# A change to a kernel

A Trainium2 kernel in raw Bass. Each change is traced through the code before it is run; then its result is given, and at the end why.

## The inputs

From the reference program:

~~~python
kernel_name = 'mk_gnn_preln_d4_gnn_r8_78c9fd'
~~~

The reference program's inputs, by name, type and shape:

~~~text
x: float32 [6250, 64]
src: int32 [206250]
dst: int32 [206250]
edge_type_16: int32 [206250]
edge_type_32: int32 [206250]
edge_weight: float32 [206250]
L1_gnn_beta: float32 [2]
L2_gnn_weight: float32 [16, 64, 64]
L3_gnn_basis: float32 [30, 64, 64]
L3_gnn_coeff: float32 [32, 30]
L3_gnn_self_weight: float32 [64, 64]
L3_gnn_bias: float32 [64]
~~~

## The kernel

This version passes the check below. Parts that the changes do not touch are left out, as marked.

~~~python
import concourse.bass as bass
from concourse import mybir
from contextlib import ExitStack
F32 = mybir.dt.float32
BF16 = mybir.dt.bfloat16
I32 = mybir.dt.int32
ALU = mybir.AluOpType
ACT = mybir.ActivationFunctionType
AX = mybir.AxisListType.X
P = 128
ITEMS = 6
RING = 6
LONG = 12
PART = 3
CREDIT = 16
D = 64
ROW = D + 1
# ... lines 18 to 23 stand in the diff
RANGE = 40.0
class Plan:
    def __init__(self, nodes, edges, rel_a, rel_b, bases):
        self.nodes, self.edges = nodes, edges
        self.rel_a, self.rel_b, self.bases = rel_a, rel_b, bases
        self.blocks = -(-nodes // P)
        self.last = nodes - (self.blocks - 1) * P
        self.lanes, self.cols = P, -(-edges // P)
# ... lines 32 to 40 stand in the diff
        slots = self.lanes * self.cols
        most = (slots + self.blocks * (P - 1)) // P
        self.groups = -(-most // ITEMS)
        self.items = self.groups * ITEMS
        self.banks = -(-self.blocks // PER_BANK)
        assert self.blocks == self.banks * PER_BANK and self.banks < 8
        assert all((b * 37) >> 8 == b // PER_BANK for b in range(self.blocks))
        assert self.last < P, "a row behind the last node serves the padding"
class At:
    def __init__(self, rnd, slot, ring=RING):
        self.turn, self.part = rnd, slot // RING
        self.rnd = rnd * (ring // RING) + self.part if ring > RING else rnd
        self.slot = slot % RING
        self.two, self.three = slot % 2, slot % 3
        self.g = rnd * ring + slot
def gnn_program(nc, x, src, dst, type_a, type_b, weight, beta, w_a, basis, coeff, w_self, bias, out):
    pl = Plan(x.shape[0], src.shape[0], w_a.shape[0], coeff.shape[0], basis.shape[0])
    NB, LANES, COLS, NI, NG = pl.blocks, pl.lanes, pl.cols, pl.items, pl.groups
    CH = pl.stage
    FULL = NB - 1 if pl.last < P else NB
    def scratch(name, shape, dt=F32):
        return nc.dram_tensor(name, shape, dt).ap()
# ... lines 63 to 68 left out
    FULL_TURNS = NI // P
    locals_ = scratch("locals_", ((FULL_TURNS + 1) * P * P,), BF16)
    ctx = ExitStack()
    with ctx:
        def sb(name, shape, dt=F32):
            return ctx.enter_context(nc.sbuf_tensor(name, shape, dt))
        def sem(name):
            return ctx.enter_context(nc.semaphore(name))
        WCOLS = (pl.rel_a + pl.rel_b + 1) * D
        ZW = max(8 * COLS, 2 * NB * D + NB * ROW + (RING + 2) * ITEMS * ROW,
# ... lines 79 to 81 left out
        pay_d = sb("pay_d", [P, max(COLS * (FIELDS + 1), 2 * SPAN + CHUNK, NB * ROW + 8 * 512)], I32)
        PC = pl.piece
        weights = sb("weights", [P, max(3 * WCOLS // 2, COLS)])
        pd = sb("pd", [P, max(NI * FIELDS, 2 * D * D)], I32)
# ... lines 86 to 95 stand in the diff
        o = TURNS * (PC * P // 2)
        low_hot = pd[:, 0:o].bitcast(BF16).rearrange("p (s c n) -> p s c n", s=TURNS, c=PC)
        even = PC * 3 * NB + PC * 3 * NB % 2
        parted = pd[:, o:o + TURNS * even // 2].bitcast(BF16).rearrange("p (s m) -> p s m", s=TURNS)
        o += TURNS * even // 2
        assert o + 2 * PC * NB <= NI * FIELDS
        exp_3 = Z[:, COLS:COLS + 3 * COLS // 2].bitcast(BF16).rearrange("p (k c) -> p k c", k=3)
        low_c, high_c = hot_c, bin_c
        item_tmp = Z[:, 6 * COLS:6 * COLS + NI]
        slot_d = sb("slot_d", [P, 2, CH, FIELDS + 1], I32)
        pdi = pd[:, 0:NI * FIELDS].rearrange("p (n f) -> p n f", f=FIELDS)
        pdf = pd[:, 0:NI * FIELDS].bitcast(F32).rearrange("p (n f) -> p n f", f=FIELDS)
# ... lines 108 to 137 left out
        assert o <= NB * ROW and o + 3 * ITEMS * ROW <= NB * (ROW + D)
        stg = pay_d[:, 2 * SPAN:2 * SPAN + 8 * 512].bitcast(F32).rearrange("p (s c) -> p s c", s=8)
        w_f32 = Z[:, 2 * NB * D:2 * NB * D + WCOLS]
        w_parts = weights[:, 0:3 * WCOLS // 2].bitcast(BF16).rearrange("p (k c) -> p k c", k=3)
        WIDE = 512
        CHUNKS = -(-NI // WIDE)
# ... lines 144 to 152 stand in the diff
        zeros_b = sb("zeros_b", [1, 512], BF16)
        neg_big = sb("neg_big", [P, 1])
# ... lines 155 to 165 stand in the diff
        wide = sb("wide", [1, 1], I32)
        guard = sb("guard", [P, 1])
        node_no = sb("node_no", [P, 2])
        cand = sb("cand", [P, P])
        node_max = sb("node_max", [P, P])
        block_max = sb("block_max", [P, 1])
        place_of = Z[0:1, COLS:COLS + NI].bitcast(I32)
# ... lines 173 to 180 stand in the diff
        score = sb("score", [P, 3, ITEMS])
        score_b = sb("score_b", [P, 2, ITEMS], BF16)
        prod = sb("prod", [P, 2, ITEMS, D])
        run = sb("run", [P, RING * ITEMS], BF16)
        rise = sb("rise", [P, 3, ITEMS])
        fall = sb("fall", [P, 2, ITEMS])
        keep = sb("keep", [P, RING, ITEMS])
        reached = hot_t[0:NB, :, :, :].rearrange("p s j n -> p (s j n)")
# ... lines 189 to 197 left out
        ps = ctx.enter_context(nc.psum_tensor("ps", [P, 8, 512], F32))
        pbig, prow, p_max, p_sum = ps[:, 0:4, :], ps[:, 4:6, :], ps[:, 6, :], ps[:, 7, :]
# ... lines 200 to 206 left out
        p_row = prow[:, :, 0:ITEMS * D].rearrange("p s (j f) -> p s j f", j=ITEMS)
        p_items = p_sum
        high_hot = pbig.rearrange("p (s a) c -> p s (a c)", s=2)[:, :, 0:PC * NB].rearrange("p s (c b) -> p s c b", c=PC)
        iota_ps = ps[:, 6, 0:P]
        node_sums = ps[:, 0:pl.banks, :].rearrange("p a c -> p (a c)")
        sums_7 = ps[:, 0:pl.banks, 0:PER_BANK * ROW].rearrange("p a (b f) -> p a b f", f=ROW)
        block_ps = pbig.rearrange("p a c -> p (a c)")
        def banked(a, width, bank):
# ... lines 215 to 227 stand in the diff
        staged = [sem("staged0"), sem("staged1")]
        scattered = [sem("scattered0"), sem("scattered1")]
        scatters_started = sem("scatters_started")
        bins_loaded_d = sem("bins_loaded_d")
        x_cleared, x_loaded = sem("x_cleared"), sem("x_loaded")
        extremes_made, extremes_turned, wide_made, guard_spread = sem("extremes_made"), sem("extremes_turned"), sem("wide_made"), sem("guard_spread")
# ... lines 234 to 239 left out
        dve_step = sem("dve_step")
# ... lines 241 to 253 left out
        gathered = [sem(f"gathered{s}") for s in range(RING)]
# ... lines 255 to 284 left out
        def run_pass(eng, steps, table=None, wanted=0, count=NG, ring=RING):
# ... lines 286 to 328 left out
            return blocks_of(slot // PER[0]) if k == 1 and slot < 2 * PER[0] else 0
        def copy_piece(eng, copy, k, at, c):
            slot = at.slot * PER[k] + c
# ... lines 332 to 338 stand in the diff
        def table_stores(k):
            return 16 * (1 + k * pl.banks)
        LOCAL_TURNS = -(-(FULL_TURNS + (NI % P > 0)) // 4)
        LOCAL_STORES = 16 * (1 + (NI % P > 0))
        LOADS = [-(-(-(-NG // RING) - s) // 2) for s in range(2)]
        LANE_CUTS = [c for c in ((0, pl.full // 16 * 16), (pl.full // 16 * 16, pl.full)) if c[0] < c[1]]
        EACH = 16 * (len(LANE_CUTS) + (pl.rest > 0))
        block = ctx.enter_context(nc.Block())
        @block.sync
        def _(sp):
            for s in chunk_stored:
                sp.sem_inc(s, 1)
            for s in chunk_kept:
                sp.sem_inc(s, 2)
            whole = pl.full * COLS
            sp.wait_ge(tails_made, 1)
            for to, given, loaded in ((wgt_c, weight, loaded_w), (dst_c, dst, loaded_dst), (src_c, src, loaded_src),
                                      (typ_c, type_a, loaded_types), (typ_b, type_b, loaded_types)):
                laned = given[0:whole].rearrange("(p c) -> p c", c=COLS)
                for start, end in LANE_CUTS:
                    sp.dma_start(to[start:end, :], laned[start:end, :]).then_inc(loaded, 16)
                if pl.rest:
                    sp.dma_start(to[pl.full:P, 0:pl.rest], given[whole:].unsqueeze(0)).then_inc(loaded, 16)
            if pl.rest:
                sp.dma_start(wgt_c[pl.full:P, pl.rest:COLS], weight[0:COLS - pl.rest].unsqueeze(0)).then_inc(loaded_w, 16)
            sp.dma_start(basis_sb, basis.rearrange("b i o -> b (i o)")).then_inc(loaded_basis, 16)
            sp.dma_start(coeff_t[:, :], coeff.rearrange("r b -> b r"), allow_slow_non_contiguous=True).then_inc(loaded_basis, 16)
            sp.dma_start(bias_sb[:, :], bias.unsqueeze(0).to_broadcast([P, D])).then_inc(loaded_small, 16)
            sp.dma_start(beta_sb[:, :], beta.unsqueeze(0).to_broadcast([P, 2])).then_inc(loaded_small, 16)
# ... lines 368 to 370 left out
            sp.dma_start(bins_dst.rearrange("(p n) f -> p (n f)", p=P), pd[:, 0:NI * FIELDS]).then_inc(pads_stored, 16)
            def stage(n, s):
                sp.dma_start(slot_d[0:LANES, s, :, :], payd[:, bass.ds((n * 2 + s) * CH, CH), :]).then_inc(staged[s], 16)
            for part, end in enumerate(pl.ends):
                sp.wait_ge(pay_ready, part + 1)
# ... lines 376 to 379 left out
                with sp.Fori(0, end - first) as t:
                    for s in range(2):
                        sp.wait_ge(scattered[s], (t + first) * (16 * CH))
                        stage(t + first, s)
            for s in range(2):
                sp.wait_ge(scattered[s], pl.stages * 16 * CH)
            sp.wait_ge(out_summed, 1)
            sp.dma_start(pd[:, 0:NI * FIELDS], bins_dst.rearrange("(p n) f -> p (n f)", p=P)).then_inc(bins_loaded_d, 16)
            sp.wait_ge(local_kept, LOCAL_TURNS)
            sp.dma_start(locals_[0:FULL_TURNS * P * P].rearrange("(c n l) -> n c l", n=P, l=P), local_t[:, 0:FULL_TURNS, :]).then_inc(local_stored, 16)
            if NI % P:
                sp.dma_start(locals_[FULL_TURNS * P * P:NI * P].rearrange("(n l) -> n l", l=P),
                             local_t[0:NI % P, FULL_TURNS, :]).then_inc(local_stored, 16)
            sp.wait_ge(local_stored, LOCAL_STORES)
            def chunk(own, c, s, size):
                sp.wait_ge(pen_made, done(own + (c - 1) * RING - 1))
                sp.dma_start(local_row[:, s, 0:size], locals_[bass.ds(c * CHUNK, size)].unsqueeze(0).to_broadcast([P, size])).then_inc(local_loaded[s], 16)
            for k in (1, 2):
                own = p_agnn[k - 1].own
                sp.wait_ge(pen_made, done(own - 1))
                for s in range(2):
                    sp.dma_start(local_row[:, s, :], locals_[s * CHUNK:(s + 1) * CHUNK].unsqueeze(0).to_broadcast([P, CHUNK])).then_inc(local_loaded[s], 16)
                for a, part in enumerate(BANKED):
                    sp.wait_ge(table_made, 1 + (k - 1) * pl.banks + a + 1)
                    sp.dma_start(tables[k].rearrange("(b p) f -> p b f", p=P)[:, part, :], tab[:, part, :]).then_inc(table_stored, 16)
# ... lines 405 to 419 left out
            if FULL < NB:
                sp.dma_start(out[FULL * P:, :], x_sb[0:pl.last, FULL, :]).then_inc(out_stored, 16)
            sp.wait_ge(out_stored, 16 * (1 + (FULL < NB)))
        @block.gpsimd
        def _(pool):
            pool.sem_inc(gathers_started, CREDIT)
# ... lines 426 to 437 left out
            def scatter(n, s):
                pool.wait_ge(staged[s], (n + 1) * 16)
                pool.sem_inc(scatters_started, 1)
                for c in range(CH):
                    nc.gpsimd.indirect_dma_start(
                        bins_dst, bass.IndirectOffsetOnAxis(ap=slot_d[0:LANES, s, c, FIELDS:FIELDS + 1], axis=0),
                        slot_d[0:LANES, s, c, 0:FIELDS], None).then_inc(scattered[s], 16)
# ... lines 445 to 473 left out
        def _(act):
# ... lines 475 to 488 left out
            def work(ps_):
# ... lines 490 to 493 left out
                def penalty(at):
                    act.wait_ge(local_loaded[at.part], 16 * (own // NG * LOADS[at.part] + at.turn + 1))
                    act.wait_ge(spread, done(own + at.g - RING))
                    nc.scalar.activation(pen_t[:, at.slot, :], local_row[:, at.part, at.slot * ITEMS * P:(at.slot + 1) * ITEMS * P],
                                         ACT.Abs, bias=less_lane[:, 0:1], scale=BIG).then_inc(pen_made, 1)
                def narrow_hots(at):
                    act.wait_ge(pen_made, done(own + at.g))
                    act.wait_ge(edge_max, done(own + at.g - RING))
                    nc.scalar.activation(hot_t[:, at.slot, :, :].rearrange("p j e -> p (j e)"), pen_t[:, at.slot, :], ACT.Relu,
                                         bias=ones[:, 0:1], scale=-1.0 / BIG).then_inc(hot_t_made, 1)
                def wide_hots(at):
                    act.wait_ge(dst_rows, done(own + at.g - 2))
                    nc.scalar.activation(hot_32[:, at.two, :, :].rearrange("p j e -> p (j e)"), pen_t[:, at.slot, :], ACT.Relu,
                                         bias=ones[:, 0:1], scale=-1.0 / BIG).then_inc(hot_32_made, 1)
# ... lines 508 to 515 left out
                def factors(at):
                    act.wait_ge(fallen, done(own + at.g))
                    act.wait_ge(added, done(own + at.g - RING))
# ... lines 519 to 523 left out
                steps = []
# ... lines 525 to 532 left out
            def build(k):
                def turned_kept(at):
                    act.wait_ge(blk_turned, done(k * NB + at.g))
                    act.wait_ge(chunk_made[PER[k] - 1], done(CB[k][-1] + at.g - 2))
                    nc.scalar.copy(ht[:, at.slot, :], p_turn[:, at.slot, :]).then_inc(ht_kept, 1)
# ... lines 538 to 542 left out
                for g in range(-1, NB):
# ... lines 544 to 547 left out
                    part = g // PER_BANK + 1
# ... lines 549 to 552 left out
            if FULL < NB:
                act.dma_start(x_sb[0:pl.last, FULL, :], x[FULL * P:, :]).then_inc(x_loaded, 16)
# ... lines 555 to 583 left out
        def _(dve):
            for s in (factor_kept, hot_f_made, hot_f_direct, multiplied, dotted, scored, group_max, max_made, risen,
                      shift_made, msg_made, added, blk_high, blk_less, blk_mid, blk_split, self_added):
                dve.sem_inc(s, CREDIT)
            steps = [0]
            def link(ins):
                steps[0] += 1
                ins.then_inc(dve_step, 1)
                dve.wait_ge(dve_step, steps[0])
            def linked(t, per, k):
                return steps[0] + t * per + k
# ... lines 595 to 600 left out
            if pl.rest:
                v.memset(dst_c[:, pl.rest:COLS], NB * P - 1)
                v.memset(src_c[:, pl.rest:COLS], NB * P - 1)
                v.memset(typ_c[:, pl.rest:COLS], 0)
                v.memset(typ_b[:, pl.rest:COLS], 0)
            v.engine_nop().then_inc(tails_made, 1)
            dve.wait_ge(iota_made, 2)
# ... lines 608 to 613 stand in the diff
            v.memset(ones[:, :], 1.0)
            v.memset(ones_b[:, :], 1.0)
# ... lines 616 to 626 stand in the diff
            link(v.tensor_scalar(wide[:, :], spread_of[:, 2:3], RANGE, None, ALU.is_gt))
            v.engine_nop().then_inc(wide_made, 1)
            dve.wait_ge(guard_spread, 1)
# ... lines 630 to 636 stand in the diff
                skip_runtime_bounds_check_because="the result of a comparison")[1][0]
            with dve.If(is_wide == 1):
                for k, (keys, less) in enumerate(((src_c, out_w), (dst_c, in_w))):
                    v.tensor_copy(key_f, keys)
                    v.tensor_copy(less, wgt_c)
                    v.memset(node_no[:, :], 0.0).then_inc(wide_set, 1)
                    dve.wait_ge(wide_set, k + 1)
                    with dve.Fori(0, NB) as b:
                        turn = k * NB + b
                        with dve.Fori(0, P) as n:
                            i = turn * P + n
                            v.tensor_scalar(tmp_c, key_f, node_no[:, 0:1], -BIG, ALU.not_equal, ALU.mult).then_inc(masked, 1)
                            dve.wait_ge(masked, i + 1)
                            v.tensor_tensor(tmp_c, tmp_c, wgt_c, ALU.add).then_inc(joined, 1)
                            v.tensor_scalar(node_no[:, 0:1], node_no[:, 0:1], 1.0, None, ALU.add).then_inc(numbered, 1)
                            dve.wait_ge(joined, i + 1)
                            dve.wait_ge(numbered, i + 1)
                            v.reduce_max(cand[:, bass.ds(n, 1)], tmp_c, AX).then_inc(reduced, 1)
                            dve.wait_ge(reduced, i + 1)
                        v.engine_nop().then_inc(cand_made, 1)
                        dve.wait_ge(cand_turned, turn + 1)
                        v.reduce_max(block_max[:, :], p_max[:, 0:P], AX).then_inc(block_max_made, 1)
                        dve.wait_ge(block_max_made, turn + 1)
                        dve.wait_ge(node_max_spread, turn + 1)
                        v.tensor_copy(node_max[:, :], p_max[:, 0:P]).then_inc(node_max_kept, 1)
                        dve.wait_ge(node_max_kept, turn + 1)
                        v.tensor_scalar(run_max[:, bass.ds(b, 1)], block_max[:, :], 1.0, None, ALU.mult)
                        with dve.Fori(0, P) as n:
                            i = turn * P + n
                            v.tensor_scalar(tmp_c, key_f, node_no[:, 1:2], node_max[:, bass.ds(n, 1)],
                                            ALU.is_equal, ALU.mult).then_inc(taken, 1)
                            dve.wait_ge(taken, i + 1)
                            v.tensor_scalar(node_no[:, 1:2], node_no[:, 1:2], 1.0, None, ALU.add).then_inc(numbered_2, 1)
                            v.tensor_tensor(less, less, tmp_c, ALU.subtract).then_inc(lessened, 1)
                            dve.wait_ge(numbered_2, i + 1)
                            dve.wait_ge(lessened, i + 1)
# ... lines 673 to 725 stand in the diff
                last = v.tensor_scalar(reached[:, c * WIDE:c * WIDE + n], iota[0:NB, 0:n], first_col[:, c:c + 1], None, ALU.is_ge)
            last.then_inc(reached_made, 1)
            dve.wait_ge(block_made, 1)
            link(v.tensor_copy(item_tmp, block_ps[:, 0:NI]))
            link(v.tensor_tensor(fresh[:, 1:NI], item_tmp[:, 1:NI], item_tmp[:, 0:NI - 1], ALU.not_equal))
            link(v.tensor_scalar(place_of, block_ps[0:1, 0:NI], -1.0, 37.0, ALU.add, ALU.mult))
            link(v.tensor_scalar(place_of, place_of, 8, None, ALU.arith_shift_right))
            link(v.tensor_scalar(place_of, place_of, float(512 - PER_BANK * ROW), float(-ROW), ALU.mult, ALU.add))
            link(v.scalar_tensor_tensor(out=place_of, in0=block_ps[0:1, 0:NI], scalar=float(ROW), in1=place_of,
                                        op0=ALU.mult, op1=ALU.add))
            by_2 = place_of.rearrange("p (n k) -> p n k", k=2)
            v.scalar_tensor_tensor(out=places[0], in0=by_2[:, :, 1], scalar=4096.0, in1=by_2[:, :, 0], op0=ALU.mult, op1=ALU.add)
            v.memset(fresh[:, 0:1], -BIG)
            link(v.tensor_scalar(fresh[:, 1:NI], fresh[:, 1:NI], -BIG, None, ALU.mult))
            v.engine_nop().then_inc(blocks_ready, 1)
# ... lines 741 to 751 left out
            def piece(at):
                cols = bass.ds(at.g * PC, PC)
                dve.wait_ge(piece_used, at.g + 1)
                v.tensor_tensor(high_hot[:, at.two, :, :], iota_ps[:, 0:NB].unsqueeze(1).to_broadcast([P, PC, NB]),
                                high_c[:, cols].unsqueeze(2).to_broadcast([P, PC, NB]), ALU.is_equal).then_inc(high_made, 1)
# ... lines 757 to 759 left out
                v.tensor_tensor(parted[:, at.slot, 0:PC * 3 * NB].rearrange("p (c k b) -> p c k b", c=PC, k=3),
                                high_hot[:, at.two, :, :].unsqueeze(2).to_broadcast([P, PC, 3, NB]),
                                exp_3[:, :, cols].rearrange("p k c -> p c k").unsqueeze(3).to_broadcast([P, PC, 3, NB]),
                                ALU.mult).then_inc(piece_made, 1)
# ... lines 764 to 821 left out
            def work(ps_):
# ... lines 823 to 826 left out
                def one_hots(at):
                    nodes = items(ps_.local, at).unsqueeze(2).to_broadcast([P, ITEMS, P])
                    every = (numbers_2 if ps_.softmax else numbers_7).unsqueeze(1).to_broadcast([P, ITEMS, P])
                    if ps_.softmax:
                        dve.wait_ge(summed, done(e + at.g - 2))
                        v.tensor_tensor(hot_f[:, at.two, :, :], every, nodes, ALU.is_equal).then_inc(hot_f_made, 1)
                    else:
                        dve.wait_ge(summed, done(e + at.g - 3))
                        v.tensor_tensor(hot_d[:, at.three, :, :], every, nodes, ALU.is_equal).then_inc(hot_f_direct, 1)
# ... lines 836 to 873 left out
                def messages(at):
                    if ps_.softmax:
                        dve.wait_ge(exp_made, done(own + at.g))
                        to, factor = msg[:, at.two, :, :], p_exp[:, at.two, :]
                    else:
                        dve.wait_ge(gathered[at.slot], (ps_.gathers(at) + 1) * (16 * ITEMS))
                        dve.wait_ge(summed, done(e + at.g - 3))
                        to, factor = msg_d[:, at.three, :, :], p_factor[:, at.three, :]
# ... lines 882 to 902 left out
                else:
                    dve.wait_ge(table_stored, table_stores(own // NG + 1))
                    steps = [(0, multiply), (0, dot_products), (0, scores), (-1, group_maxima), (-1, new_maxima), (-1, rises),
# ... lines 906 to 911 left out
            def build(k):
# ... lines 913 to 927 left out
                def self_sums(at):
                    dve.wait_ge(self_made, done(at.g))
                    v.tensor_tensor(x_sb[:, at.g, :], x_sb[:, at.g, :], p_sum[:, 0:D], ALU.add).then_inc(self_added, 1)
# ... lines 931 to 957 left out
            v.engine_nop().then_inc(weights_split, 1)
# ... lines 959 to 963 left out
            v.tensor_tensor(tab_0, h_sb[:, :, :], bc(col_a[:, :]), ALU.mult).then_inc(table_made, 1)
            dve.wait_ge(bins_loaded_d, 16)
            for b in range(LOCAL_TURNS):
                dve.wait_ge(local_turned, b + 1)
                whole = min(4, FULL_TURNS - 4 * b)
                last = v.tensor_copy(local_t[:, 4 * b:4 * b + whole, :], p_sum[:, 0:whole * P].rearrange("p (c l) -> p c l", l=P)) if whole else None
                if NI % P and whole < 4:
                    last = v.tensor_copy(local_t[0:NI % P, FULL_TURNS, :], p_sum[0:NI % P, whole * P:(whole + 1) * P])
                last.then_inc(local_kept, 1)
# ... lines 973 to 991 left out
            v.engine_nop().then_inc(units_made, 1)
# ... lines 993 to 1000 left out
            v.engine_nop().then_inc(units_made, 1)
# ... lines 1002 to 1013 left out
            v.tensor_tensor(x_sb[:, :, :], x_sb[:, :, :], sq, ALU.add).then_inc(out_made, 1)
        @block.tensor
        def _(pe):
            for s in (dst_rows, spread, edge_max, summed, blk_turned, self_made, *chunk_made):
                pe.sem_inc(s, CREDIT)
            mm = nc.tensor.matmul
            pe.wait_ge(consts_made, 1)
            pe.wait_ge(extremes_made, 1)
            for k in range(2):
                last = mm(p_max[0:1, k * P:(k + 1) * P], extremes[:, k:k + 1], ident[:, :], start=True, stop=True)
            last.then_inc(extremes_turned, 1)
            pe.wait_ge(wide_made, 1)
            mm(p_max[:, 2 * P:2 * P + 1], ones[0:1, :], spread_of[0:1, 0:1], start=True, stop=True).then_inc(guard_spread, 1)
# ... lines 1027 to 1029 left out
            with pe.If(is_wide == 1):
                with pe.Fori(0, 2 * NB) as b:
                    pe.wait_ge(cand_made, b + 1)
                    mm(p_max[:, 0:P], cand[:, :], ident[:, :], start=True, stop=True).then_inc(cand_turned, 1)
                    pe.wait_ge(block_max_made, b + 1)
                    mm(p_max[:, 0:P], block_max[:, 0:1].to_broadcast([P, P]), ident[:, :],
                       start=True, stop=True).then_inc(node_max_spread, 1)
            pe.wait_ge(loaded_basis, 32)
            for k in range(8):
                if k >= 4:
                    pe.wait_ge(relw_kept, k - 3)
# ... lines 1041 to 1051 stand in the diff
                last = mm(pbig[:, c, 0:n], ones_b[0:NB, :], reached[:, c * WIDE:c * WIDE + n], start=True, stop=True)
            last.then_inc(block_made, 1)
            pe.sem_inc(piece_used, TURNS)
            mm(iota_ps, ones[0:1, :], iota[0:1, 0:P], start=True, stop=True).then_inc(iota_spread, 1)
            mm(p_sum[:, 0:3 * NB], zeros[0:1, :], iota[0:1, 0:3 * NB], start=True, stop=False)
            def sum_piece(at):
                pe.wait_ge(piece_made, at.g + 1)
                for c in range(PC):
                    last = mm(p_sum[:, 0:3 * NB], low_hot[:, at.slot, c, :], parted[:, at.slot, c * 3 * NB:(c + 1) * 3 * NB],
                              start=False, stop=False)
                last.then_inc(piece_used, 1)
            run_pass(pe, [(0, sum_piece)], count=COLS // PC, ring=TURNS)
            mm(p_sum[:, 0:3 * NB], zeros[0:1, :], iota[0:1, 0:3 * NB], start=False, stop=True).then_inc(out_summed, 1)
            def work(ps_):
                e, own = ps_.every, ps_.own
                def rows_of_destinations(at):
                    pe.wait_ge(hot_32_made, done(own + at.g))
                    pe.wait_ge(multiplied, done(own + at.g - 2))
                    for j in range(ITEMS):
                        of_block = unit[:, bass.ds(place_at(at, j), D)]
                        last = mm(p_row[:, at.two, j, :], hot_32[:, at.two, j, :], of_block, start=True, stop=True)
                    last.then_inc(dst_rows, 1)
                def spread_scores(at):
# ... lines 1075 to 1077 left out
                    for a in range(2):
                        mm(p_v[:, a, 0:HALF * P], less_ident_b[:, :], pen_t[:, at.slot, a * HALF * P:(a + 1) * HALF * P],
                           start=True, stop=False)
                        for j in range(HALF):
                            last = mm(p_v[:, a, j * P:(j + 1) * P],
                                      score_b[:, at.two, a * HALF + j:a * HALF + j + 1].to_broadcast([P, P]),
                                      ident_b[:, :], start=False, stop=j == HALF - 1)
                    last.then_inc(spread, 1)
                def maxima_of_edges(at):
# ... lines 1087 to 1089 left out
                    for j in range(ITEMS):
                        k = at.slot * ITEMS + j
                        last = mm(p_max[:, j:j + 1], hot_t[:, at.slot, j, :], run[:, k:k + 1], start=True, stop=True)
                    last.then_inc(edge_max, 1)
                def sums_per_item(at):
# ... lines 1095 to 1098 left out
                    for j in range(ITEMS):
                        last = mm(p_items[:, j * ROW:(j + 1) * ROW], hot_f[:, at.two, j, :], msg[:, at.two, j, :],
                                  start=True, stop=True)
                    last.then_inc(summed, 1)
                def sums_per_node(at):
# ... lines 1104 to 1108 left out
                    for j in range(ITEMS):
                        given = msg_d[:, at.three, j, :] if ps_.scaled else rows[:, at.slot, j, :]
                        last = mm(node_sums[:, bass.ds(place_at(at, j), ROW)], hot_d[:, at.three, j, :], given, start=False, stop=False)
                    last.then_inc(summed, 1)
# ... lines 1113 to 1115 left out
                else:
# ... lines 1117 to 1121 left out
                    for a in range(pl.banks):
                        last = mm(ps[:, a, :], zeros_b[0:1, 0:P], zeros_b[0:1, :], start=False, stop=True)
                    last.then_inc(sums_closed, 1)
            def build(k):
                first_col_of = (0, pl.rel_a * D)[k]
                def turn_blocks(at):
                    pe.wait_ge(blk_split, done(k * NB + at.g))
                    for q in range(2):
                        last = nc.tensor.transpose(p_turn[:, at.slot, q * P:(q + 1) * P], h_parts[:, at.slot, q * P:(q + 1) * P], ident_b[:, :])
                    last.then_inc(blk_turned, 1)
                def product(to, at, col, n):
                    for part, q in enumerate((0, 0, 1)):
                        last = mm(to, ht[:, at.slot, q * P:(q + 1) * P], w_parts[:, part, col:col + n],
                                  start=part == 0, stop=part == 2)
                    return last
                def products(at):
# ... lines 1138 to 1141 left out
                    for c in range(PER[k]):
                        pe.wait_ge(chunk_kept[c], CB[k][c] + at.g + 3 - BANKS[k])
                        product(pbig[:, bank(k, at, c), :], at, first_col_of + c * 512, 512).then_inc(chunk_made[c], 1)
# ... lines 1145 to 1149 left out
            for b in range(LOCAL_TURNS):
                if b:
                    pe.wait_ge(local_kept, b)
                for c in range(4 * b, min(4 * b + 4, FULL_TURNS + (NI % P > 0))):
                    n = min(P, NI - c * P)
                    last = nc.tensor.transpose(p_sum[0:n, c % 4 * P:(c % 4 + 1) * P], pdf[:, c * P:c * P + n, 1], ident[:, :])
                last.then_inc(local_turned, 1)
# ... lines 1157 to 1166 left out
def kernel(x, src, dst, edge_type_16, edge_type_32, edge_weight, L1_gnn_beta, L2_gnn_weight,
# ... lines 1168 to 1176 left out
    for name, a in given.items():
        a = np.ascontiguousarray(a)
        arrays[f"in_{name}"] = a
        args.append(nc.dram_tensor(f"in_{name}", a.shape, mybir.dt.from_np(a.dtype), kind="ExternalInput").ap())
# ... lines 1181 to 1184 left out
~~~

## The check

Each version is built for the chip and then run in the instruction-level simulator with its race detector on. The run must end, and the outputs must be finite and agree with the reference within bounds. A version can fail by a data race, a semaphore race, a deadlock, NaN or inf, wrong values, a read of memory that it has not written, or a refusal by the build. The simulator fills memory that was never written with NaN and refuses most reads of bytes that still belong to an earlier tile.

## Change 1, to the kernel above

~~~diff
--- before.py
+++ after.py
@@ -18,6 +18,7 @@
 FIELDS = 6
 PER_BANK = 7
 BIG = float(2 ** 100)
+MARK = float(2 ** 20)
 LN_EPS = 1e-5
 TURNS = 4
 NORM_EPS = 1e-12
@@ -32,9 +33,9 @@
         self.full, self.rest = edges // self.cols, edges % self.cols
         self.stage = max(c for c in range(1, 27) if self.cols % (2 * c) == 0)
         self.stages = self.cols // (2 * self.stage)
-        ends = [min(3, self.stages), min(8, self.stages)]
+        ends = [min(2, self.stages)]
         while ends[-1] < self.stages:
-            ends.append(min(ends[-1] + 12, self.stages))
+            ends.append(min(ends[-1] + min(8 * len(ends), 1024 // (2 * self.stage)), self.stages))
         self.ends = sorted(set(ends))
         assert self.ends[0] > 1
         self.piece = max(c for c in range(1, 14) if self.cols % c == 0)
@@ -86,10 +87,10 @@
         def zcol(k, dt=F32):
             return Z[0:LANES, k * COLS:(k + 1) * COLS].bitcast(dt) if dt != F32 else Z[0:LANES, k * COLS:(k + 1) * COLS]
         src_c, dst_c, typ_c = zcol(0, I32), zcol(1, I32), zcol(2, I32)
-        wgt_c, pos_c, tmp_c, run_c = zcol(3), zcol(5), zcol(6), zcol(7)
+        wgt_c, pos_c, tmp_c, earlier = zcol(3), zcol(5), zcol(6), zcol(7)[0:NB, :]
         bin_c, hot_c = zcol(4, BF16)[:, 0:COLS], zcol(4, BF16)[:, COLS:2 * COLS]
-        tmp_i, run_i = zcol(6, I32), zcol(7, I32)
-        out_w, in_w, key_f, out_exp = zcol(5), zcol(7), zcol(4), zcol(3)
+        tmp_i, lane_i = zcol(6, I32), zcol(5, I32)
+        out_w, in_w, out_exp = zcol(5), zcol(7), zcol(3)
         payd = pay_d[0:LANES, 0:COLS * (FIELDS + 1)].rearrange("p (c f) -> p c f", f=FIELDS + 1)
         paydf = pay_d[0:LANES, 0:COLS * (FIELDS + 1)].bitcast(F32).rearrange("p (c f) -> p c f", f=FIELDS + 1)
         typ_b = weights[0:LANES, 0:COLS].bitcast(I32)
@@ -144,9 +145,13 @@
         iota = sb("iota", [P, WIDE])
         iota_b = sb("iota_b", [P, P], BF16)
         lane = sb("lane", [P, 1])
+        lane_64 = sb("lane_64", [P, 1])
         ident = sb("ident", [P, P])
         ident_b = sb("ident_b", [P, P], BF16)
         before = sb("before", [P, P])
+        marked_before = sb("marked_before", [P, P], BF16)
+        one_col = sb("one_col", [P, 2 * NB - 1], BF16)
+        bin_rows = sb("bin_rows", [P, NB], BF16)
         ones = sb("ones", [P, P])
         ones_b = sb("ones_b", [P, P], BF16)
         zeros = sb("zeros", [P, P])
@@ -155,11 +160,9 @@
         coeff_t = sb("coeff_t", [pl.bases, pl.rel_b])
         bias_sb = sb("bias_sb", [P, D])
         beta_sb = sb("beta_sb", [P, 2])
-        lane_bin = sb("lane_bin", [P, NB])
-        bin_items = sb("bin_items", [P, NB])
-        bin_items_i = sb("bin_items_i", [P, NB], I32)
-        bin_first = sb("bin_first", [P, NB])
-        bin_from = sb("bin_from", [P, NB])
+        bin_total = sb("bin_total", [NB, 1], I32)
+        bin_items = sb("bin_items", [NB, 1])
+        bin_start = sb("bin_start", [NB, 1])
         first_col = sb("first_col", [NB, CHUNKS])
         extremes = sb("extremes", [P, 2])
         spread_of = sb("spread_of", [1, 3])
@@ -173,8 +176,17 @@
         packs = sb("packs", [1, NI // 2], I32)
         places = packs[0:1, 0:NI // 2], ITEMS // 2
         fresh = sb("fresh", [P, NI])
+        key_f = fresh[:, 0:COLS]
+        MOST = max(b - a for a, b in zip([0] + pl.ends, pl.ends)) * 2 * CH
+        assert MOST <= 1024
+        from_high = sb("from_high", [P, MOST], BF16)
+        from_low = sb("from_low", [NB, MOST], BF16)
         idx = sb("idx", [P, RING, ITEMS], I32)
         hot_t = sb("hot_t", [P, RING, ITEMS, P], BF16)
+        TURNED = 4
+        assert 2 * COLS <= RING * ITEMS * P and COLS <= NI
+        hot_cols = [fresh[:, 0:COLS].bitcast(BF16)[:, k * COLS:(k + 1) * COLS] for k in range(2)]
+        hot_cols += [hot_t.rearrange("p s j e -> p (s j e)")[:, k * COLS:(k + 1) * COLS] for k in range(2)]
         local_t = hot_t.rearrange("p s j e -> p (s j e)")[:, 0:(FULL_TURNS + 1) * P].rearrange("p (c l) -> p c l", l=P)
         less_ident_b = sb("less_ident_b", [P, P], BF16)
         less_lane = sb("less_lane", [P, 1])
@@ -215,13 +227,16 @@
             return a[:, bank * 512:bank * 512 + PER_BANK * ROW].rearrange("p (b f) -> p b f", f=ROW)[:, :, 0:width]
         def by_bank(a):
             return a.rearrange("p (a b) f -> p a b f", b=PER_BANK)
-        p_cnt, p_col, p_turn = prow[:, 0, :], prow[:, 1, :], prow[:, :, 0:P].bitcast(BF16)
+        p_col, p_turn = prow[:, 1, :], prow[:, :, 0:P].bitcast(BF16)
+        p_count = block_ps[0:NB, 0:COLS]
+        p_rank = pbig.rearrange("p (s a) c -> p s (a c)", s=2)
         loaded_dst, loaded_src, loaded_w, loaded_types = sem("loaded_dst"), sem("loaded_src"), sem("loaded_w"), sem("loaded_types")
         loaded_basis, loaded_small = sem("loaded_basis"), sem("loaded_small")
         iota_made, consts_made = sem("iota_made"), sem("consts_made")
         relw_made, relw_kept, relw_stored = sem("relw_made"), sem("relw_kept"), sem("relw_stored")
         pads_made, pads_stored = sem("pads_made"), sem("pads_stored")
-        counted, offsets_made, first_made, first_col_made = sem("counted"), sem("offsets_made"), sem("first_made"), sem("first_col_made")
+        hot_col_made, hot_col_used, items_made, first_col_made = sem("hot_col_made"), sem("hot_col_used"), sem("items_made"), sem("first_col_made")
+        from_made, ranks_taken = sem("from_made"), sem("ranks_taken")
         first_col_kept, reached_made, block_made = sem("first_col_kept"), sem("reached_made"), sem("block_made")
         blocks_ready = sem("blocks_ready")
         pay_ready = sem("pay_ready")
@@ -332,7 +347,7 @@
             eng.wait_ge(chunk_made[c], done(CB[k][c] + at.g))
             eng.wait_ge(chunk_stored[slot], (stores_before(k, slot) + at.rnd) * 16 + 1)
             copy(stg[:, slot, :], pbig[:, bank(k, at, c), :]).then_inc(chunk_kept[c], 1)
-        FREE = 2 * pl.stages // 5 + 1
+        FREE = pl.stages // 5
         PACE = COLS // PC // (pl.stages - FREE)
         assert (pl.stages - FREE - 1) * PACE + PACE // 2 < COLS // PC
         BANKED = [slice(a * PER_BANK, (a + 1) * PER_BANK) for a in range(pl.banks)]
@@ -608,6 +623,10 @@
             v.tensor_scalar(ident[:, :], iota[:, 0:P], lane[:, 0:1], None, ALU.is_equal)
             v.tensor_scalar(ident_b[:, :], iota[:, 0:P], lane[:, 0:1], None, ALU.is_equal)
             v.tensor_scalar(before[:, :], iota[:, 0:P], lane[:, 0:1], None, ALU.is_gt)
+            v.tensor_scalar(marked_before[:, :], iota[:, 0:P], lane[:, 0:1], MARK, ALU.is_equal, ALU.mult)
+            v.memset(one_col[:, :], 0.0)
+            v.memset(from_high[:, :], 0.0)
+            v.tensor_scalar(lane_64[:, :], lane[:, 0:1], -64.0, None, ALU.add)
             v.tensor_scalar(less_ident_b[:, :], iota[:, 0:P], lane[:, 0:1], -1.0, ALU.is_equal, ALU.mult)
             v.tensor_scalar(less_lane[:, :], lane[:, 0:1], -BIG, None, ALU.mult)
             v.tensor_copy(iota_b[:, :], iota[:, 0:P])
@@ -616,11 +635,21 @@
             v.memset(zeros[:, :], 0.0)
             v.memset(zeros_b[:, :], 0.0)
             link(v.memset(neg_big[:, :], -BIG))
-            v.memset(lane_bin[:, :], 0.0).then_inc(consts_made, 1)
+            v.memset(one_col[:, NB - 1:NB], 1.0)
+            v.tensor_tensor(marked_before[:, :], marked_before[:, :], before[:, :], ALU.add)
+            v.tensor_scalar(bin_rows[0:64, :], iota[0:64, 0:NB], lane[0:64, 0:1], None, ALU.is_equal)
+            link(v.tensor_scalar(bin_rows[64:P, :], iota[64:P, 0:NB], lane_64[64:P, 0:1], None, ALU.is_equal))
+            v.engine_nop().then_inc(consts_made, 1)
             dve.wait_ge(loaded_w, EACH + 16 * (pl.rest > 0))
             link(v.tensor_scalar(tmp_c, wgt_c, -1.0, None, ALU.mult))
             v.reduce_max(extremes[:, 0:1], wgt_c, AX)
             v.reduce_max(extremes[:, 1:2], tmp_c, AX).then_inc(extremes_made, 1)
+            dve.wait_ge(extremes_made, 1)
+            dve.wait_ge(loaded_dst, EACH)
+            link(v.tensor_scalar(tmp_i, dst_c, 7, None, ALU.arith_shift_right))
+            link(v.tensor_copy(bin_c, tmp_i))
+            link(v.tensor_scalar(tmp_i, dst_c, 127, None, ALU.bitwise_and))
+            link(v.tensor_copy(paydf[:, :, 1], tmp_i))
             dve.wait_ge(extremes_turned, 1)
             link(v.reduce_max(spread_of[:, 0:2], p_max[0:1, 0:2 * P].rearrange("p (k l) -> p k l", k=2), AX))
             link(v.tensor_tensor(spread_of[:, 2:3], spread_of[:, 0:1], spread_of[:, 1:2], ALU.add))
@@ -630,7 +659,6 @@
             link(v.tensor_copy(guard[:, :], p_max[:, 2 * P:2 * P + 1]))
             link(v.tensor_scalar(out_w, wgt_c, guard[:, 0:1], None, ALU.subtract))
             link(v.tensor_copy(in_w, out_w))
-            dve.wait_ge(loaded_dst, EACH)
             dve.wait_ge(loaded_src, EACH)
             is_wide = nc.values_load_multi_w_load_instructions(
                 wide[0:1, 0:1], engines=[dve.engine], min_val=0, max_val=1,
@@ -673,53 +701,52 @@
                 v.engine_nop().then_inc(wide_set, 1)
             link(v.tensor_tensor(tmp_c, out_w, in_w, ALU.add))
             v.engine_nop().then_inc(less_guard, 1)
+            def hot_col(turn, b, cut):
+                dve.wait_ge(hot_col_used, turn - TURNED + CREDIT + 1)
+                v.tensor_scalar(hot_cols[turn % TURNED][:, cut], bin_c[:, cut], float(b), None, ALU.is_equal).then_inc(hot_col_made, 1)
+            for b in range(NB):
+                hot_col(b, b, slice(0, COLS))
+            dve.wait_ge(hot_col_used, NB + CREDIT)
             dve.wait_ge(exps_made, 1)
-            link(v.tensor_scalar(tmp_i, dst_c, 7, None, ALU.arith_shift_right))
-            link(v.tensor_copy(bin_c, tmp_i))
-            link(v.tensor_scalar(tmp_i, dst_c, 127, None, ALU.bitwise_and))
-            link(v.tensor_copy(paydf[:, :, 1], tmp_i))
-            with dve.Fori(0, NB) as b:
-                v.tensor_scalar(hot_c, bin_c, iota[0:LANES, bass.ds(b, 1)], None, ALU.is_equal, ALU.add,
-                                accum_out=lane_bin[0:LANES, bass.ds(b, 1)]).then_inc(dve_step, 1)
-                dve.wait_ge(dve_step, linked(b, 1, 1))
-            steps[0] += NB
-            v.engine_nop().then_inc(counted, 1)
-            dve.wait_ge(offsets_made, 1)
-            link(v.tensor_scalar(bin_items_i[:, :], p_cnt[:, 64:64 + NB], float(P - 1), None, ALU.add))
-            link(v.tensor_scalar(bin_items_i[:, :], bin_items_i[:, :], 7, None, ALU.arith_shift_right))
-            link(v.tensor_copy(bin_items[:, :], bin_items_i[:, :]))
-            link(v.tensor_tensor_scan(bin_first[:, :], bin_items[:, :], zeros[:, 0:NB], 0.0, ALU.add, ALU.add))
-            link(v.tensor_tensor(bin_first[:, :], bin_first[:, :], bin_items[:, :], ALU.subtract))
-            v.engine_nop().then_inc(first_made, 1)
-            link(v.tensor_scalar(bin_from[:, :], bin_first[:, :], float(P), -1.0, ALU.mult, ALU.add))
-            link(v.tensor_tensor(bin_from[0:LANES, :], bin_from[0:LANES, :], p_cnt[0:LANES, 0:NB], ALU.add))
+            link(v.tensor_tensor_scan(earlier, p_count, tmp_c[0:NB, :], 0.0, ALU.add, ALU.bypass))
+            link(v.tensor_scalar(bin_total[:, :], earlier[:, COLS - 1:COLS], float(P - 1), None, ALU.add))
+            link(v.tensor_scalar(bin_total[:, :], bin_total[:, :], 7, None, ALU.arith_shift_right))
+            v.tensor_copy(bin_items[:, :], bin_total[:, :]).then_inc(items_made, 1)
+            link(v.tensor_tensor(earlier, earlier, p_count, ALU.subtract))
+            dve.wait_ge(first_col_made, 1)
+            link(v.tensor_scalar(bin_start[:, :], p_col[0:NB, 0:1], float(P), None, ALU.mult))
             link(v.memset(pos_c, 0.0))
             dve.wait_ge(loaded_types, 2 * EACH)
-            for start, end in zip([0] + pl.ends, pl.ends):
+            for part, (start, end) in enumerate(zip([0] + pl.ends, pl.ends)):
                 cut = slice(start * 2 * CH, end * 2 * CH)
-                with dve.Fori(0, NB) as b:
-                    run_from = bin_from[0:LANES, bass.ds(b, 1)]
-                    v.tensor_scalar(hot_c[:, cut], bin_c[:, cut], iota[0:LANES, bass.ds(b, 1)], None, ALU.is_equal).then_inc(dve_step, 1)
-                    dve.wait_ge(dve_step, linked(b, 5, 1))
-                    v.tensor_tensor_scan(run_c[:, cut], hot_c[:, cut], hot_c[:, cut], run_from, ALU.add, ALU.bypass).then_inc(dve_step, 1)
-                    dve.wait_ge(dve_step, linked(b, 5, 2))
-                    v.tensor_tensor(tmp_c[:, cut], hot_c[:, cut], run_c[:, cut], ALU.mult).then_inc(dve_step, 1)
-                    v.tensor_scalar(run_from, run_c[:, cut.stop - 1:cut.stop], 1.0, None, ALU.mult).then_inc(dve_step, 1)
-                    dve.wait_ge(dve_step, linked(b, 5, 4))
-                    v.tensor_tensor(pos_c[:, cut], pos_c[:, cut], tmp_c[:, cut], ALU.add).then_inc(dve_step, 1)
-                    dve.wait_ge(dve_step, linked(b, 5, 5))
-                steps[0] += 5 * NB
+                n = cut.stop - cut.start
+                if part:
+                    dve.wait_ge(hot_col_used, NB + part * NB + CREDIT)
+                link(v.tensor_scalar(earlier[:, cut], earlier[:, cut], bin_start[:, 0:1], None, ALU.add))
+                link(v.tensor_copy(from_high[0:NB, 0:n], earlier[:, cut]))
+                link(v.tensor_tensor(earlier[:, cut], earlier[:, cut], from_high[0:NB, 0:n], ALU.subtract))
+                link(v.tensor_copy(from_high[64:64 + NB, 0:n], earlier[:, cut]))
+                v.tensor_tensor(from_low[:, 0:n], earlier[:, cut], from_high[64:64 + NB, 0:n], ALU.subtract).then_inc(from_made, 1)
+                def take_ranks(b):
+                    turn = part * NB + b
+                    dve.wait_ge(hot_col_used, NB + turn + CREDIT + 1)
+                    v.tensor_tensor(pos_c[:, cut], pos_c[:, cut], p_rank[:, turn % 2, 0:n], ALU.max).then_inc(ranks_taken, 1)
+                for b in range(NB + 2):
+                    if b < NB:
+                        hot_col(NB + part * NB + b, b, cut)
+                    if b >= 2:
+                        take_ranks(b - 2)
+                dve.wait_ge(ranks_taken, (part + 1) * NB)
                 v.tensor_copy(payd[:, cut, 0], src_c[:, cut])
                 for field, typ, rels in ((4, typ_c, pl.rel_a), (5, typ_b, pl.rel_b)):
                     v.scalar_tensor_tensor(out=payd[:, cut, field], in0=src_c[:, cut], scalar=float(rels), in1=typ[:, cut],
                                            op0=ALU.mult, op1=ALU.add)
-                link(v.tensor_copy(tmp_i[:, cut], pos_c[:, cut]))
-                link(v.tensor_scalar(run_i[:, cut], tmp_i[:, cut], 127, None, ALU.bitwise_and))
+                link(v.tensor_scalar(tmp_i[:, cut], pos_c[:, cut], -MARK, None, ALU.add))
+                link(v.tensor_scalar(lane_i[:, cut], tmp_i[:, cut], 127, None, ALU.bitwise_and))
                 link(v.tensor_scalar(tmp_i[:, cut], tmp_i[:, cut], 7, None, ALU.arith_shift_right))
-                link(v.scalar_tensor_tensor(out=payd[:, cut, FIELDS], in0=run_i[:, cut], scalar=float(NI), in1=tmp_i[:, cut],
+                link(v.scalar_tensor_tensor(out=payd[:, cut, FIELDS], in0=lane_i[:, cut], scalar=float(NI), in1=tmp_i[:, cut],
                                             op0=ALU.mult, op1=ALU.add))
                 v.engine_nop().then_inc(pay_ready, 1)
-            dve.wait_ge(first_col_made, 1)
             for c in range(CHUNKS):
                 link(v.tensor_scalar(first_col[:, c:c + 1], p_col[0:NB, 0:1], float(-c * WIDE), None, ALU.add))
                 n = min(WIDE, NI - c * WIDE)
@@ -1041,11 +1068,32 @@
                 mm(pbig[0:pl.rel_b, k % 4, :], coeff_t[:, :], basis_sb[:, k * 512:(k + 1) * 512],
                    start=True, stop=True).then_inc(relw_made, 1)
             pe.wait_ge(relw_kept, 8)
-            pe.wait_ge(counted, 1)
-            mm(p_cnt[0:LANES, 0:NB], before[0:LANES, 0:LANES], lane_bin[0:LANES, :], start=True, stop=True)
-            mm(p_cnt[:, 64:64 + NB], ones[0:LANES, :], lane_bin[0:LANES, :], start=True, stop=True).then_inc(offsets_made, 1)
-            pe.wait_ge(first_made, 1)
-            mm(p_col[0:NB, 0:1], bin_first[0:1, :], ones[0:1, 0:1], start=True, stop=True).then_inc(first_col_made, 1)
+            pe.sem_inc(hot_col_used, CREDIT)
+            for b in range(NB):
+                pe.wait_ge(hot_col_made, b + 1)
+                for c in range(0, COLS, 512):
+                    n = min(512, COLS - c)
+                    last = mm(p_count[:, c:c + n], one_col[:, NB - 1 - b:2 * NB - 1 - b], hot_cols[b % TURNED][:, c:c + n],
+                              start=b == 0, stop=b == NB - 1)
+                last.then_inc(hot_col_used, 1)
+            pe.wait_ge(items_made, 1)
+            mm(p_col[0:NB, 0:1], before[0:NB, 0:NB], bin_items[:, :], start=True, stop=True).then_inc(first_col_made, 1)
+            for part, (start, end) in enumerate(zip([0] + pl.ends, pl.ends)):
+                pe.wait_ge(from_made, part + 1)
+                begin, n = start * 2 * CH, (end - start) * 2 * CH
+                for b in range(NB):
+                    turn = part * NB + b
+                    hot = hot_cols[(NB + turn) % TURNED]
+                    pe.wait_ge(hot_col_made, NB + turn + 1)
+                    if turn > 1:
+                        pe.wait_ge(ranks_taken, turn - 1)
+                    for c in range(0, n, 512):
+                        k = min(512, n - c)
+                        to = p_rank[:, turn % 2, c:c + k]
+                        mm(to, marked_before[:, :], hot[:, begin + c:begin + c + k], start=True, stop=False)
+                        mm(to, bin_rows[0:64 + NB, b:b + 1].to_broadcast([64 + NB, P]), from_high[0:64 + NB, c:c + k], start=False, stop=False)
+                        last = mm(to, bin_rows[0:NB, b:b + 1].to_broadcast([NB, P]), from_low[:, c:c + k], start=False, stop=True)
+                    last.then_inc(hot_col_used, 1)
             pe.wait_ge(reached_made, 1)
             for c in range(CHUNKS):
                 n = min(WIDE, NI - c * WIDE)
~~~

### Trace

1. Hunks in order.
 - `MARK` = 2^20.
 - `ends` is re-cut and limited by `1024 // (2 * self.stage)`.
 - Z views: column 7 becomes `earlier` (first NB rows), column 5 gains `lane_i`, and `key_f` leaves column 4.
 - New tiles: `lane_64`, `marked_before`, `one_col`, `bin_rows`, `bin_total`, `bin_items`, `bin_start`, `from_high` [P, MOST], `from_low` [NB, MOST]. Four `hot_cols` are laid over `fresh` and `hot_t`, and `key_f` is now in `fresh`.
 - PSUM: `p_count` over banks 0-3 and `p_rank` as two halves of banks 0-3; `p_cnt` goes.
 - Semaphores: `hot_col_made`, `hot_col_used`, `items_made`, `from_made`, `ranks_taken` replace `counted`, `offsets_made`, `first_made`.
 - `FREE` is smaller.
 - DVE: new constants, early `bin_c` and field 1, counting by one-hots, ranks by parts.
 - PE: counting matmuls, prefix matmul, rank matmuls.

2. Part sizes. `ends` starts at 2 stages, at most 2*2*26 = 104 columns. Later parts add at most 1024 // (2*stage) stages, so n <= 1024. `assert MOST <= 1024` agrees, and one half of `p_rank` is two banks. Matmul pieces begin at multiples of 512, so none crosses a bank.

3. Constants. `marked_before` is first MARK on the diagonal. After `link(v.memset(neg_big...))`, an in-order wait behind it, `before` is added. Its entries are 2^20 on the diagonal, 1 above it and 0 below, all exact in BF16. `one_col` is zeroed before the link and its middle column set afterwards. `bin_rows[0:64]` compares with `lane`; `bin_rows[64:P]` compares with `lane_64`, and both of its inputs start at partition 64. The last one is linked, then `consts_made` rises. PE waits `consts_made`, so these bytes are written before any matmul reads them.

4. Early bins. Can the write of `tmp_i` overtake the reduce that reads `tmp_c`, the same Z column 6? `dve.wait_ge(extremes_made, 1)` stands between and closes it. `loaded_dst` has moved up in front of the shift, and the tails of `dst_c` were set by DVE itself. `key_f` had to leave column 4 because `bin_c` now lives through the wide branch; `fresh` has NI >= COLS columns by assertion, and `hot_cols` are first written after that branch.

5. Count. PE adds CREDIT 16 to `hot_col_used`. DVE turn 0 waits 0-4+16+1 = 13, turn 3 waits 16, turn 4 waits 17, which is PE's first release, and the buffer index 4 % 4 = 0 matches it. The lhsT slice `one_col[:, NB-1-b : 2*NB-1-b]` puts the 1 at output row b. `start=b == 0` holds for each bank's first matmul, and later ones accumulate. `dve.wait_ge(hot_col_used, NB + CREDIT)` is met after the last group. The scan has one PSUM input, `p_count`, and one SBUF input, which is legal. `exps_made` is waited before `earlier` replaces `in_w` and `pos_c` replaces `out_w`.

6. Prefix. `bin_total` goes through +127 and >>7, then `bin_items` is copied with `items_made`. `before[0:NB, 0:NB]` gives row m the sum over k < m: the exclusive start. `p_col` lies in bank 5, away from `p_rank`, so its later read in `first_col` still finds it. The wait on `first_col_made` moved up in DVE order and still covers that read.

7. Ranks. For lane m, bin b, column c the sum is MARK*hot + lanes before m in that bin + start and earlier columns. The own bin carries MARK, so the max over bins picks it while positions stay under 2^20; `-MARK` removes it. The split into high, next and low BF16 pieces gives about 24 bits. The intra-bin order changes, but each edge keeps a distinct slot.

8. Handshake of the rank loop. DVE makes hot 0, 1 and 2, then takes rank 0 after `hot_col_used >= NB + 0 + 17`. PE's turn 2 waits `ranks_taken >= 1`, so the half it overwrites has been read. Hot turn NB+3 needs only the release of turn NB-1. No circular wait appears. In part 1, `NB + part*NB + CREDIT` frees `from_high` and `from_low` before they are rewritten. `from_made` comes after the subtract that read `p_count`, so bank 0 is not overwritten early.

9. Operands of the split. The lines are
 `link(v.tensor_copy(from_high[64:64 + NB, 0:n], earlier[:, cut]))` and
 `v.tensor_tensor(from_low[:, 0:n], earlier[:, cut], from_high[64:64 + NB, 0:n], ALU.subtract)`.
 The copy has a single input, so moving from partition 0 to 64 raises no question of paired inputs. What about the `tensor_tensor`? `earlier` is `zcol(7)[0:NB, :]`, a view of the SBUF tile Z starting at partition 0, quadrant 0. `from_high[64:64 + NB]` is an SBUF tile starting at partition 64, quadrant 2. Both are tensor inputs. The Trainium skill, under VectorE's "Two Vector instructions with no wait between them", says the compiler back end compares the start partitions of the SBUF inputs of `tensor_tensor`, among others, and refuses an instruction where they differ, with NCC_IBIR297. It also describes such an instruction as one that can hang the chip with a later Vector instruction. Nothing in the printed code moves either operand.

10. Is another pair alike? The preceding subtract uses `earlier` and `from_high[0:NB, 0:n]`, both at partition 0. `bin_rows[64:P]` uses `iota[64:P]` and `lane_64[64:P]`, matched. `take_ranks` mixes SBUF and PSUM, both at 0. The fault stands alone, on a line emitted for every part.

11. Remaining place: PE's `bin_rows[0:64 + NB]` against `from_high[0:64 + NB]`. Both start at 0, and rows NB..63 are the memset zeros, so nothing unwritten is read. ACT's relw staging and the exps lie in omitted lines and are not judged.

12. Weighing. The algorithm, credits and PSUM reuse hold on the printed lines. The subtract with SBUF inputs at partitions 0 and 64 breaks an operand rule regardless of schedule and is met while building, before any simulated step. The expected result is a refusal by the build.

Verdict before the run: the build refuses it (chance of passing: 7 in 100).

### Result

The version failed with a data race.

~~~text
RaceCondition: Serialization hazard (Vector (DVE) instruction with SBUF inputs in different quadrants then Vector (DVE) read through the second SBUF read interface): the earlier instruction is DVE instruction #102 and engine DVE is only synchronized with DVE instructions through #101 when the current instruction issues; the earlier instruction's two SBUF tensor inputs start in different quadrants (groups of 32 partitions), the current one has two SBUF tensor inputs or may run in a two-port perf mode (trn2: and reads a quadrant of the earlier one's second input), and the engine does not wait until it is empty before any instruction after the earlier one, the current one included: it can hang.
Earlier instruction:
I-5119 : DVE TensorTensor wait:S[dve_step]>=24 out=[dt.bfloat16@from_low_set:[[832, 49], [1, 104]]] in=[dt.float32@Z_set+11284:[[12896, 49], [1, 104]], dt.bfloat16@from_high_set+53248:[[832, 49], [1, 104]]] op=AluOpType.subtract  update:S[from_made]++1
Current instruction:
I-5121 : DVE TensorScalarPtr wait:S[hot_col_used]>=62 out=[dt.bfloat16@fresh_set+1612:[[3324, 128], [1, 104]]] in=[dt.bfloat16@Z_set+12896:[[25792, 128], [1, 104]], 0] op0=AluOpType.is_equal reverse0=False op1=AluOpType.bypass reverse1=False apply_transpose=False is_tensor_scalar_addr=False is_scalar_tensor_tensor=False is_tensor_tensor_scan=False negate_second_output=False  update:S[hot_col_made]++1
~~~

## Trying a fix

Step 9 found it: `from_low`'s subtract is I-5119, reading `Z_set+11284` (partition 0) and `from_high_set+53248` (64 * 832, partition 64). I-5121, turn 49's `hot_col`, waits `hot_col_used` >= 62, not for I-5119. Separately, `take_ranks` lacks a wait on its previous `pos_c` write.

~~~diff
--- before.py
+++ after.py
@@ -727,8 +727,11 @@
                 link(v.tensor_tensor(earlier[:, cut], earlier[:, cut], from_high[0:NB, 0:n], ALU.subtract))
                 link(v.tensor_copy(from_high[64:64 + NB, 0:n], earlier[:, cut]))
-                v.tensor_tensor(from_low[:, 0:n], earlier[:, cut], from_high[64:64 + NB, 0:n], ALU.subtract).then_inc(from_made, 1)
+                link(v.tensor_copy(from_low[:, 0:n], earlier[:, cut]))
+                v.tensor_tensor(from_low[:, 0:n], earlier[:, cut], from_low[:, 0:n], ALU.subtract).then_inc(from_made, 1)
                 def take_ranks(b):
                     turn = part * NB + b
                     dve.wait_ge(hot_col_used, NB + turn + CREDIT + 1)
+                    if turn:
+                        dve.wait_ge(ranks_taken, turn)
                     v.tensor_tensor(pos_c[:, cut], pos_c[:, cut], p_rank[:, turn % 2, 0:n], ALU.max).then_inc(ranks_taken, 1)
                 for b in range(NB + 2):
~~~

The BF16 middle piece is first copied into `from_low`, so both subtract inputs start at partition 0 and the values stay the same. `from_low` is free by the existing `hot_col_used` wait, and the in-place write names equal elements. The added `ranks_taken` wait counts only earlier DVE takes, so it cannot deadlock; PE's turn orders takes only through turn - 2. The main risk is a later fault in the ranks or the reused storage that the first error hid. Chance of passing: 77 in 100.

The patched version passed the check.

The pass confirms that the check reports no second-interface hazard and no other fault with both edits in place; the patched version was not run on a chip. It cures the quadrant fault and keeps the whole change, at the price of one more linked copy per part. The `ranks_taken` wait was never tested alone, so no run shows that the check requires it. The patch puts that wait before every take but the first, also where a `hot_col` already stands between two takes.

## Why change 1 failed

The deciding rule is the hang rule under the skill's VectorE heading on two Vector instructions with no wait between them. The first instruction has two SBUF tensor inputs that start in different quadrants. On trn2 a later one can hang with it when there is no wait on the first, no explicit DRAIN and no held instruction up to and including the later one, and both read a common quadrant through the second interface. `hot_col`'s `tensor_scalar` may read two ports. It covers all 128 partitions, and the subtract's second input spans 64 to 112.

`from_made` is awaited only by PE, and the releases that turn 49's `hot_col` needs come from counting matmuls. `hot_col` is not held: first inputs and outputs both start in quadrant 0. Before the change, the paired SBUF inputs in the printed rank loop all started at partition 0.

The skill says the pair can hang trn2, so a chip is exposed. It also says the compiler back end refuses such a `tensor_tensor` with NCC_IBIR297; this check's build let it through to the simulator.

The trace in hindsight. Step 9 found the right operands and named the hang, but rested on the back end's refusal. The hang rule's clauses were not run: what follows, does it wait on the subtract, does it read a shared quadrant. `hot_col(NB + part * NB + b, b, cut)` comes next, and in the first part its wait, NB + 13, is below the NB + CREDIT that DVE has already awaited. Step 12 then expected the refusal while building, though the skill ties it to the compiler back end, which the check does not name.

Step 12's claim that the credits hold on the printed lines misses a second gap. `take_ranks` reads and rewrites `pos_c[:, cut]`, but its `hot_col_used` wait covers only PE's turn, which needs `ranks_taken` >= turn - 1, so the preceding maximum is not awaited. The last three takes of a part have no `hot_col` between them. Step 8 checked the buffers that DVE and PE share, not `pos_c`. The skill reports stale reads for a same-engine read after write on Vector with no semaphore wait and no other Vector instruction between the two; those takes have no other Vector instruction between them, and their `hot_col_used` wait does not cover the preceding take. No run shows the check reporting it: the failing run stopped earlier, and the patched version already had the wait.

To carry over. When a change gives a Vector instruction two SBUF tensor inputs starting in different 32-partition quadrants, follow the next Vector instructions for a shared second-port quadrant, until a wait on the first, an explicit DRAIN or a held instruction closes the window. When it adds a running update such as the maximum into `pos_c`, check that each turn waits for the preceding one on the same engine, or that an explicit drain stands between them.
